# First layer norm's statistics moved to the scalar engine, activation split moved to the vector engine, edge one-hot loop unrolled

A Trainium2 kernel in raw Bass, reviewed for correctness before it was run.

## The reference

~~~python
import numpy as np
import jax
import jax.numpy as jnp
def _softmax(x, axis=-1):
    return jax.nn.softmax(x, axis=axis)
def _gelu(x):
    return jax.nn.gelu(x, approximate=True)
def _silu(x):
    return jax.nn.silu(x)
def _sigmoid(x):
    return jax.nn.sigmoid(x)
def _layernorm(x, axis=-1, eps=1e-05):
    m = jnp.mean(x, axis=axis, keepdims=True)
    v = jnp.var(x, axis=axis, keepdims=True)
    return (x - m) / jnp.sqrt(v + eps)
def _scatter_add(tgt, idx, src, axis=0):
    return tgt.at[idx].add(src)
def _segment_sum(src, seg, n):
    return jax.ops.segment_sum(src, seg, n)
kernel_name = 'mk_gps_d1_gnn_r32_6d92fe'
def setup_inputs(seed: int=0):
    np.random.seed(seed)
    _w = jnp.asarray
    def _rec_inputs():
        import jax
        import jax.numpy as jnp
        _gk = jax.random.key(seed)
        x = -0.0003019 + 1 * jax.random.normal(jax.random.fold_in(_gk, 1), (625, 1024), jnp.float32)
        src = jax.random.randint(jax.random.fold_in(_gk, 2), (10000,), 0, 625, jnp.int32)
        dst = jax.random.randint(jax.random.fold_in(_gk, 3), (10000,), 0, 625, jnp.int32)
        _o = jnp.argsort(dst, stable=True)
        src = src[_o]
        dst = dst[_o]
        return (x, src, dst)
    x, src, dst = _rec_inputs()
    def _L0_gnn_setup():
        import jax, jax.numpy as jnp
        import numpy as np
        N, IN_FEAT, OUT_FEAT, HEADS, E = (625, 1024, 256, 4, 10000)
        NEG_SLOPE = 0.2
        key = jax.random.key(seed)
        k1, k2, k3, k4, k5, k6 = jax.random.split(key, 6)
        h = jax.random.normal(k1, (N, IN_FEAT), dtype=jnp.float32)
        src = jax.random.randint(k2, (E,), 0, N, dtype=jnp.int32)
        dst = jax.random.randint(k3, (E,), 0, N, dtype=jnp.int32)
        W = jax.random.normal(k4, (HEADS, IN_FEAT, OUT_FEAT), dtype=jnp.float32) * (1.0 / np.sqrt(IN_FEAT))
        a_l = jax.random.normal(k5, (HEADS, OUT_FEAT), dtype=jnp.float32) * (1.0 / np.sqrt(OUT_FEAT))
        a_r = jax.random.normal(k6, (HEADS, OUT_FEAT), dtype=jnp.float32) * (1.0 / np.sqrt(OUT_FEAT))
        return {'h': h, 'W': W, 'a_l': a_l, 'a_r': a_r, 'src': src, 'dst': dst}
    _L0_gnn_all = _L0_gnn_setup()
    _L0_gnn_in = {k: v for k, v in _L0_gnn_all.items() if k in ('W', 'a_l', 'a_r')}
    del _L0_gnn_all
    def _L0_mix_setup():
        import jax, jax.numpy as jnp
        import numpy as np
        B, S, D_MODEL, N_HEADS = (4, 256, 1024, 16)
        D_K = D_MODEL // N_HEADS
        key = jax.random.key(seed)
        k1, k2, k3 = jax.random.split(key, 3)
        x = jax.random.normal(k1, (B, S, D_MODEL), dtype=jnp.float32)
        w_qkv = jax.random.normal(k2, (D_MODEL, 3 * D_MODEL), dtype=jnp.float32) * (1.0 / np.sqrt(D_MODEL))
        w_o = jax.random.normal(k3, (D_MODEL, D_MODEL), dtype=jnp.float32) * (1.0 / np.sqrt(D_MODEL))
        return {'x': x, 'w_qkv': w_qkv, 'w_o': w_o}
    _L0_mix_all = _L0_mix_setup()
    _L0_mix_in = {k: v for k, v in _L0_mix_all.items() if k in ('w_qkv', 'w_o')}
    del _L0_mix_all
    def _L0_ffn_setup():
        import jax, jax.numpy as jnp
        import numpy as np
        IN_FEATURES = 1024
        OUT_FEATURES = 1024
        B, S = (8, 128)
        key = jax.random.key(seed)
        kx, kw = jax.random.split(key)
        x = jax.random.normal(kx, (B, S, IN_FEATURES), dtype=jnp.float32)
        weight = jax.random.normal(kw, (OUT_FEATURES, IN_FEATURES), dtype=jnp.float32) * 0.1
        bias = jnp.zeros((OUT_FEATURES,), dtype=jnp.float32)
        return {'x': x, 'weight': weight, 'bias': bias}
    _L0_ffn_all = _L0_ffn_setup()
    _L0_ffn_in = {k: v for k, v in _L0_ffn_all.items() if k in ('weight', 'bias')}
    del _L0_ffn_all
    return {'x': x, 'src': src, 'dst': dst, 'L0_gnn_W': _L0_gnn_in['W'], 'L0_gnn_a_l': _L0_gnn_in['a_l'], 'L0_gnn_a_r': _L0_gnn_in['a_r'], 'L0_mix_w_qkv': _L0_mix_in['w_qkv'], 'L0_mix_w_o': _L0_mix_in['w_o'], 'L0_ffn_weight': _L0_ffn_in['weight'], 'L0_ffn_bias': _L0_ffn_in['bias']}
def reference(x, src, dst, L0_gnn_W, L0_gnn_a_l, L0_gnn_a_r, L0_mix_w_qkv, L0_mix_w_o, L0_ffn_weight, L0_ffn_bias):
    import jax
    import jax.numpy as jnp
    def _L0_gnn_ref(h, W, a_l, a_r, src, dst):
        import jax, jax.numpy as jnp
        import numpy as np
        N, IN_FEAT, OUT_FEAT, HEADS, E = (625, 1024, 256, 4, 10000)
        NEG_SLOPE = 0.2
        z = jnp.einsum('ni,hif->nhf', h, W)
        el = jnp.einsum('nhf,hf->nh', z, a_l)
        er = jnp.einsum('nhf,hf->nh', z, a_r)
        e = jax.nn.leaky_relu(el[src] + er[dst], NEG_SLOPE)
        m = jax.ops.segment_max(e, dst, num_segments=N)
        ex = jnp.exp(e - m[dst])
        s = jax.ops.segment_sum(ex, dst, num_segments=N)
        alpha = ex / s[dst]
        out = jax.ops.segment_sum(alpha[:, :, None] * z[src], dst, num_segments=N)
        return out.reshape(N, HEADS * OUT_FEAT)
    def _L0_mix_ref(x, w_qkv, w_o):
        import jax, jax.numpy as jnp
        import numpy as np
        B, S, D_MODEL, N_HEADS = (4, 256, 1024, 16)
        D_K = D_MODEL // N_HEADS
        b, s, dm = x.shape
        h, d = (N_HEADS, D_K)
        qkv = (x @ w_qkv).reshape(b, s, 3, h, d)
        q, k, v = (qkv[:, :, 0], qkv[:, :, 1], qkv[:, :, 2])
        q = jax.nn.elu(q) + 1.0
        k = jax.nn.elu(k) + 1.0
        kv = jnp.einsum('bnhd,bnhf->bhdf', k, v)
        k_sum = k.sum(axis=1)
        numerator = jnp.einsum('bnhd,bhdf->bnhf', q, kv)
        denominator = jnp.einsum('bnhd,bhd->bnh', q, k_sum)[..., None] + 1e-06
        attn = (numerator / denominator).reshape(b, s, dm)
        return attn @ w_o
    def _L0_ffn_ref(x, weight, bias):
        import jax, jax.numpy as jnp
        import numpy as np
        IN_FEATURES = 1024
        OUT_FEATURES = 1024
        B, S = (8, 128)
        w_scale = jnp.mean(jnp.abs(weight))
        q_weight = jnp.sign(weight) * (jnp.abs(weight) > 0.5 * w_scale).astype(weight.dtype)
        i_scale = jnp.max(jnp.abs(x)) / 127.0
        q_input = jnp.clip(jnp.round(x / i_scale), -128.0, 127.0)
        out = jnp.einsum('bsk,ok->bso', q_input, q_weight) * w_scale * i_scale
        out = out + bias
        return out
    xn = _layernorm(x, axis=-1)
    x = x + _L0_gnn_ref(xn, L0_gnn_W, L0_gnn_a_l, L0_gnn_a_r, src, dst) + _L0_mix_ref(xn[None], L0_mix_w_qkv, L0_mix_w_o)[0]
    x = x + _L0_ffn_ref(_layernorm(x, axis=-1)[None], L0_ffn_weight, L0_ffn_bias)[0]
    return x
_drawn_inputs = setup_inputs
def setup_inputs(seed=0):
    import zlib
    import numpy as np
    out = dict(_drawn_inputs(seed))
    spreads = {'L0_ffn_bias': (0.0, 0.1)}
    factors = {}
    for name, (base, spread) in spreads.items():
        noise = np.random.default_rng([zlib.crc32(name.encode()), seed]).standard_normal(out[name].shape)
        drawn = base * np.exp(spread * noise) if base else spread * noise
        out[name] = jnp.asarray(drawn.astype(out[name].dtype))
    for name, factor in factors.items():
        out[name] = (out[name] * factor).astype(out[name].dtype)
    return out
~~~

## The kernel before

This version passed the check below.

Parts that the change does not touch are left out, as marked.

~~~python
import concourse.bass as bass
from concourse import mybir
from contextlib import ExitStack
def gps_layer(nc, x, edges, a_lr, weights, ffn_weights, bias, out):
    f32, f32r, bf16 = mybir.dt.float32, mybir.dt.float32r, mybir.dt.bfloat16
    f16, i16, i32, fp8 = mybir.dt.float16, mybir.dt.int16, mybir.dt.int32, mybir.dt.float8e4
    ALU, ACT = mybir.AluOpType, mybir.ActivationFunctionType
    AX = mybir.AxisListType
    ds = bass.ds
    N, D = x.shape
    P = 125
    NT = N // P
    KT = D // 128
    HEADS, F = 4, 256
    CH = 512
    DK, PAIR = 64, 128
    NPAIR = D // PAIR
    HP = NPAIR // 2
    E = edges.shape[1]
    ET = E // P
    SEG = ET // NT
    RING = SEG // 2
    STATS = 8
    QUAD = 4
    HALF = (N + 1) // 2 + 1
    NPAD = 2 * ((N + 1) // 2)
    BASE = 4096
    GROUP_SEGS = [(0, 1), (2, 3), (4,)]
    NG = len(GROUP_SEGS)
    assert max(len(g) for g in GROUP_SEGS) * SEG * P < BASE and NT * P == N and ET * P == E
    MAGIC = 12582912.0
    NEG = -1.0e38
    NEG_FLOOR = -4.0e37
    SLOPE, LN_EPS, DEN_EPS = 0.2, 1e-5, 1e-6
    Z_CH, KV_CH = 2, 4
    N1 = N // 2 // 2 * 2
    HALVES = [(slice(0, N1), slice(0, N1)), (slice(N1 - N % 2, N), slice(N1, N))]
    ELS = 4
    RQ = (Z_CH + KV_CH) * KT
    UPS = 2 * NT
    NU = D // CH * KT
    ctx = ExitStack()
    with ctx:
        base = (nc.sbuf_base + 31) // 32 * 32
        AREA = 60480
        RAW, WHI, WLO = 126016, 134208, 142400
        KVO, CNT, MSK, ELB, GAT = 150592, 154752, 161024, 167296, 172320
        PHI, TERN, TMP, FRAW, IOTA, END = 174752, 184992, 193184, 203424, 207520, 208800
        ctx.enter_context(nc.sbuf_tensor("arena", [128, END], mybir.dt.uint8))
        def at(name, shape, dtype, offset):
            return nc.alloc_sbuf_tensor_at(name, shape, dtype, offset=base + offset)
        def sb(name, shape, dtype=f32):
            return ctx.enter_context(nc.sbuf_tensor(name, shape, dtype))
        x_sb = at("x_sb", [P, NT, D], f32, 0)
        act_hi = at("act_hi", [128, KT, N], f32r, 20480)
        act_lo = at("act_lo", [128, KT, N], f32r, 40480)
        z_hi = at("z_hi", [P, NT, D], f32r, AREA)
        z_lo = at("z_lo", [P, NT, D], f32r, AREA + 20480)
        k_sb = at("k_sb", [P, NT, CH], f32, AREA + 40960)
        v_sb = at("v_sb", [P, NT, HP, PAIR + 1], f32, AREA + 51200)
        onehot_dst = at("onehot_dst", [P, RING, NPAD], bf16, AREA)
        onehot_src = at("onehot_src", [P, RING, HALF], bf16, AREA + 20032)
        csum = at("csum", [P, NT, HALF], f32, AREA + 32768)
        row_t_sb = at("row_t_sb", [128, 2, 4, P], f32, AREA + 40960)
        alr = at("alr", [P, 2, D], f32, AREA + 48512)
        edge_i = at("edge_i", [P, 2, ET], i32, AREA + 56704)
        half_i = at("half_i", [P, 2, ET], i32, AREA + 57344)
        dst_f = at("dst_f", [P, ET], f32, AREA + 57984)
        src_half = at("src_half", [P, ET], f32, AREA + 58304)
        src_worth = at("src_worth", [P, ET], f32, AREA + 58624)
        wo_hi = at("wo_hi", [128, KT, D], f32r, AREA)
        wo_lo = at("wo_lo", [128, KT, D], f32r, AREA + 32768)
        w_raw = at("w_raw", [128, QUAD, CH], f32, RAW)
        w_hi = at("w_hi", [128, QUAD, CH], f32r, WHI)
        w_lo = at("w_lo", [128, QUAD, CH], f32r, WLO)
        tern = at("tern", [128, KT, D], fp8, TERN)
# ... lines 77 to 87 left out
        pt_lo = at("pt_lo", [P, NT, P], f32r, GAT + 17632)
        diag = at("diag", [P, 2, NT, P], f32, FRAW)
        quant_rows = at("quant_rows", [P, 2, D], bf16, AREA)
        junk = at("junk", [P, ELS, F], f32, GAT)
        centred = at("centred", [P, NT, D], f32, RAW)
        f_raw = at("f_raw", [128, 2, CH], f32, FRAW)
        above = at("above", [128, 2, CH], fp8, IOTA)
        bias_sb = at("bias_sb", [P, D], f32, PHI)
        quant_t = at("quant_t", [128, 2, KT, 128], bf16, PHI + 4096)
        tmp = at("tmp", [P, NT, CH], f32, TMP)
        unpack = at("unpack", [P, NT, HALF], f32, TMP)
        rows = at("rows", [P, 2, D], f32, TMP)
        iota = at("iota", [P, NPAD], f16, IOTA)
        ident = sb("ident", [128, 128])
        ident_bf = sb("ident_bf", [128, 128], bf16)
        ones = sb("ones", [128, 128])
        zeros = sb("zeros", [P, CH], f16)
        bn = sb("bn", [P, 4, 6])
        mv = sb("mv", [P, 2])
        ln = sb("ln", [P, NT, 9])
        elr = sb("elr", [P, NT, 2 * HEADS])
        sm = sb("sm", [P, UPS, 6])
        ssum = sb("ssum", [P, UPS])
        rsum = sb("rsum", [P, UPS])
        den = sb("den", [P, 2, 2 * NPAIR])
        amax = sb("amax", [P, NT])
        extremes = sb("extremes", [P, NT, 6])
        abs_sum = sb("abs_sum", [128, NU + 1])
        scales = sb("scales", [128, 8])
        ps = ctx.enter_context(nc.psum_tensor("ps", [128, 8, 512], f32))
        pt_ps = ps[:, 5:8, :].rearrange("p b (c q) -> p (b c) q", q=128)
        AGG = 7
        def sem(name):
            return ctx.enter_context(nc.semaphore(name))
        edges_in, alr_in, bias_in = sem("edges_in"), sem("alr_in"), sem("bias_in")
        row_t_in = sem("row_t_in")
        x_in = [sem(f"x_in{t}") for t in range(NT)]
        raw_in = [sem(f"raw_in{s}") for s in range(QUAD)]
        f_in = [sem(f"f_in{s}") for s in range(2)]
        consts = sem("consts")
        zeros_in = sem("zeros_in")
        kv_zero = sem("kv_zero")
        idx = sem("idx")
        oh_ready, oh_used = sem("oh_ready"), sem("oh_used")
        count_done = sem("count_done")
        bank_free = sem("bank_free")
        ln_a, ln_std = sem("ln_a"), sem("ln_std")
        row_mid, row_ready, row_t = sem("row_mid"), sem("row_ready"), sem("row_t")
        act_ready = sem("act_ready")
        up = sem("up")
        w_hi_ready, w_ready = sem("w_hi_ready"), sem("w_ready")
        w_used = sem("w_used")
        proj_done = sem("proj_done")
        z_hi_ready, z_used = sem("z_hi_ready"), sem("z_used")
        el = sem("el")
        diag_ready = sem("diag_ready")
        el_ps, el_free = sem("el_ps"), sem("el_free")
        st = sem("st")
        exps = sem("exps")
        pr = sem("pr")
        pt_done, pt_hi_ready, pt_ready = sem("pt_done"), sem("pt_hi_ready"), sem("pt_ready")
# ... lines 149 to 151 left out
        q_done, q_min, q_exp, q_ready = sem("q_done"), sem("q_min"), sem("q_exp"), sem("q_ready")
        ones_v, kv_done, kv_free = sem("ones_v"), sem("kv_done"), sem("kv_free")
        f_abs, fscale, fs_ps = sem("f_abs"), sem("fscale"), sem("fs_ps")
        f_above, f_tern = sem("f_above"), sem("f_tern")
        num_done, at_den, at_rec, attn_ready = sem("num_done"), sem("at_den"), sem("at_rec"), sem("attn_ready")
        attn_t, attn_hi, attn_lo = sem("attn_t"), sem("attn_hi"), sem("attn_lo")
        wo_done, x1, centred_in = sem("wo_done"), sem("x1"), sem("centred_in")
        ln_b, ln_p = sem("ln_b"), sem("ln_p")
        gm, gm_ps = sem("gm"), sem("gm_ps")
        held, quant, rounded = sem("held"), sem("quant"), sem("rounded")
        quant_ps, quant_ready = sem("quant_ps"), sem("quant_ready")
        biased, ffn_done, y_ready, stored = sem("biased"), sem("ffn_done"), sem("y_ready"), sem("stored")
        LNS, LNB = 9, 10
        PARTS = [(0, CH), (CH, D)]
        LAST_PARTS = [(0, CH), (CH, CH + CH // 2), (CH + CH // 2, D)]
        NUNIT = HEADS * NT
        UNIT_STEPS = [5, 6, 7, 9, 10, 11, 12, 13, 14, 15]
        PHI_UNIT = UNIT_STEPS.index(KT + 1)
        EL_STEP = 1
        def unit(u):
            return u // NT, u % NT
        def stream_q(i):
            return RQ + i if i < QUAD else RQ + QUAD + 2 * (i - QUAD) + 1
        def stream_o(i):
            return RQ + QUAD + 2 * i if i < NU - QUAD else RQ + NU + i
        NSTREAM = RQ + 2 * NU
        EARLY = RQ + QUAD
        PB = [3, 3, 2]
# ... lines 180 to 187 left out
        def _(sp):
            CUTS = [(0, P // 16 * 16), (P // 16 * 16, P)]
# ... lines 190 to 192 left out
            for t in range(NT):
                for lo, hi in CUTS:
                    sp.dma_start(x_sb[lo:hi, t, :], x[t * P + lo:t * P + hi, :]).then_inc(x_in[t], 16)
            for s in range(QUAD):
                sp.dma_start(w_raw[:, s, :], weights[s]).then_inc(raw_in[s], 16)
# ... lines 198 to 211 left out
            QA = EARLY // QUAD + 1
# ... lines 213 to 231 left out
            for t in range(NT):
                for i, (lo, hi) in enumerate(parts_of(t)):
                    sp.wait_ge(y_ready, 2 * t + i + 1)
                    for r0, r1 in CUTS:
                        sp.dma_start(out[t * P + r0:t * P + r1, lo:hi], x_sb[r0:r1, t, lo:hi]).then_inc(stored, 16)
            sp.wait_ge(stored, 2 * 16 * (2 * NT + 1))
        @block.gpsimd
        def _(pool):
            pool.memset(zeros[:], 0.0).then_inc(zeros_in, 1)
            pool.iota(iota[:], [[1, NPAD]], base=0, channel_multiplier=0,
                      allow_small_or_imprecise_dtypes=True).then_inc(consts, 1)
            pool.memset(ones[:], 1.0).then_inc(consts, 1)
            pool.memset(ident[:], 0.0).then_inc(consts, 1)
            pool.wait_ge(consts, 3)
            pool.affine_select(out=ident[:], in_=ident[:], compare_op=ALU.not_equal, fill=1.0, base=0,
                               pattern=[[-1, 128]], channel_multiplier=1).then_inc(consts, 1)
            pool.memset(kv_blocks[:], 0.0).then_inc(kv_zero, 1)
            def lo_quad(q):
                for s in range(QUAD):
                    pool.wait_ge(w_hi_ready, q * QUAD + (s + 1))
                    pool.tensor_tensor(w_lo[:, s, :], w_raw[:, s, :], w_hi[:, s, :].bitcast(f32),
                                       ALU.subtract).then_inc(w_ready, 1)
            lo_quad(0)
            for t in range(NT):
                for b in range(2):
                    pool.wait_ge(row_t_in, 2 * t + b + 1)
                    sl = (slice(None), slice(4 * b, 4 * b + 4), slice(t * P, (t + 1) * P))
                    pool.tensor_tensor(act_lo[sl], row_t_sb[:, b, :, :], act_hi[sl].bitcast(f32),
                                       ALU.subtract).then_inc(act_ready, 1)
            with pool.Fori(1, EARLY // QUAD) as q:
                lo_quad(q)
            def lo_q(i):
                pool.wait_ge(w_hi_ready, stream_q(i) + 1)
                pool.tensor_tensor(w_lo[:, i % QUAD, :], w_raw[:, stream_q(i) % QUAD, :],
                                   w_hi[:, i % QUAD, :].bitcast(f32), ALU.subtract).then_inc(w_ready, 1)
            def lo_o(i):
                c, k = i // KT, i % KT
                pool.wait_ge(w_hi_ready, stream_o(i) + 1)
                pool.tensor_tensor(wo_lo[:, k, c * CH:(c + 1) * CH], w_raw[:, stream_o(i) % QUAD, :],
                                   wo_hi[:, k, c * CH:(c + 1) * CH].bitcast(f32),
                                   ALU.subtract).then_inc(w_ready, 1)
            for i in range(NU):
                lo_o(i)
                if i + QUAD < NU:
                    lo_q(i + QUAD)
            pool.wait_ge(bias_in, 2 * 16)
            for t in range(NT):
                pool.wait_ge(centred_in, t + 1)
                pool.tensor_tensor(x_sb[:, t, :], x_sb[:, t, :], bias_sb[:], ALU.add).then_inc(biased, 1)
        @block.scalar
        def _(act):
            def hi_unit(slot):
                act.activation(w_hi[:, slot, :], w_raw[:, slot, :], ACT.Copy).then_inc(w_hi_ready, 1)
            def row(t):
                act.wait_ge(ln_a, LNS * t + 5)
                act.activation(ln[:, t, 1:2], ln[:, t, 0:1], ACT.Sqrt).then_inc(ln_std, 1)
                if t >= 2:
                    act.wait_ge(row_t, 2 * (t - 1))
                act.activation(rows[:, t % 2, :], x_sb[:, t, :], ACT.Identity, bias=ln[:, t, 7:8]).then_inc(row_mid, 1)
                act.wait_ge(row_mid, t + 1)
                act.wait_ge(ln_a, LNS * (t + 1))
                act.activation(rows[:, t % 2, :], rows[:, t % 2, :], ACT.Identity, scale=ln[:, t, 6:7])\
                   .then_inc(row_ready, 1)
            def split_rows(t):
                for b in range(2):
                    src = pt_ps[:, 4 * b:4 * b + 4, :P]
                    act.wait_ge(row_t, 2 * t + b + 1)
                    act.activation(act_hi[:, 4 * b:4 * b + 4, t * P:(t + 1) * P], src, ACT.Copy)
                    if t >= 1:
                        act.wait_ge(act_ready, 2 * (t - 1) + b + 1)
                    act.activation(row_t_sb[:, b, :, :], src, ACT.Copy).then_inc(row_t_in, 1)
            def copy_counts(g):
                for nt in range(NT):
                    act.wait_ge(count_done, g * NT + nt + 1)
                    act.activation(packed[:, g, nt, :], ps[:P, nt, :HALF], ACT.Copy).then_inc(bank_free, 1)
            def abs_of(pair):
                for u in (2 * pair, 2 * pair + 1):
                    act.wait_ge(f_in[u % 2], 16 * (u // 2 + 1))
                    act.activation(f_raw[:, u % 2, :], f_raw[:, u % 2, :], ACT.Abs,
                                   accum_out=abs_sum[:, u:u + 1]).then_inc(f_abs, 1)
            row(0)
            for s in range(QUAD):
                act.wait_ge(raw_in[s], 16)
                hi_unit(s)
            row(1)
            abs_of(0)
            for t in range(NT):
                split_rows(t)
                if t + 2 < NT:
                    abs_of(t * 2 + 1)
                    row(t + 2)
                    abs_of(t * 2 + 2)
                elif t + 2 == NT:
                    abs_of(NU // 2 - 1)
                if t in (0, 2):
                    copy_counts(t // 2)
            copy_counts(2)
            def step_split(ci, k, q):
                s = k % QUAD
                act.wait_ge(raw_in[s], q * 16 + 16)
                if k < KT - 1:
                    act.wait_ge(w_used, ci * (KT - 1) + (k + 1))
                else:
                    act.wait_ge(proj_done, ci * NT + NT)
                hi_unit(s)
            with act.Fori(0, Z_CH) as c:
                for k in range(KT - 1):
                    step_split(c, k, c * 2 + (k // QUAD + 1))
                for nt in range(NT):
                    act.wait_ge(proj_done, c * NT + (nt + 1))
                    act.wait_ge(z_used, c * NT + (nt + 1))
                    act.activation(tmp[:, nt, :], ps[:P, nt, :], ACT.Copy).then_inc(bank_free, 1)
                step_split(c, KT - 1, c * 2 + 2)
                for nt in range(NT):
                    act.wait_ge(bank_free, (c + NG) * NT + (nt + 1))
                    act.activation(z_hi[:, nt, ds(c * CH, CH)], tmp[:, nt, :], ACT.Copy).then_inc(z_hi_ready, 1)
            def copy_k(j):
                for nt in range(NT):
                    act.wait_ge(proj_done, (j * 2 + Z_CH) * NT + (nt + 1))
                    act.wait_ge(k_ready, j * NT + (nt + 1))
                    act.activation(tmp[:, nt, :], ps[:P, nt, :], ACT.Copy).then_inc(bank_free, 1)
            def exp_k(j):
                for nt in range(NT):
                    act.wait_ge(k_min, j * NT + (nt + 1))
                    act.activation(k_sb[:, nt, :], k_sb[:, nt, :], ACT.Exp).then_inc(k_exp, 1)
            def exps_of(u, un):
# ... lines 358 to 360 left out
                act.activation(exp_a[:], score[:, b, :], ACT.Exp, bias=sm[:, u, 2:3]).then_inc(exps, 1)
                act.activation(exp_b[:], score[:, b, :], ACT.Exp, bias=sm[:, u, 3:4], scale=SLOPE).then_inc(exps, 1)
            with act.Fori(0, 2) as j:
                for g in range(2 * KT):
                    if g == EL_STEP + 1:
                        act.wait_ge(el_ps, j * 2 + 2)
                        for a in range(2):
                            act.activation(el_rows[:, a, :].rearrange("p (c q) -> p c q", q=P),
                                           pt_ps[:P, a * NT:(a + 1) * NT, :P], ACT.Copy).then_inc(el_free, 1)
                        exps_of(0, j * UPS)
                    if g in UNIT_STEPS:
                        u = UNIT_STEPS.index(g)
                        act.wait_ge(pt_done, j * UPS + (u + 1))
                        act.wait_ge(agg_done, j * UPS + (u + 1))
                        act.activation(pt_hi[:], pt_ps[:P, 0:NT, :P], ACT.Copy).then_inc(pt_hi_ready, 1)
                        if u + 1 < UPS:
                            exps_of(u + 1, j * UPS + (u + 1))
                    if g == KT - 1:
                        copy_k(j)
                    elif g == 2 * KT - 1:
                        for nt in range(NT):
# ... lines 382 to 384 left out
                            act.activation(v_sb[:, nt, :, 0:PAIR],
                                           ps[:P, nt, :].rearrange("p (r f) -> p r f", f=PAIR),
                                           ACT.Copy).then_inc(bank_free, 1)
                    ci = j * 2 + (Z_CH + g // KT)
                    step_split(ci, g % KT, ci * 2 + (g % KT // QUAD + 1))
                    if g == KT - 1:
                        exp_k(j)
            def hi_at(dst, pos):
                act.wait_ge(raw_in[pos % QUAD], 16 * (pos // QUAD + 1))
                act.activation(dst, w_raw[:, pos % QUAD, :], ACT.Copy).then_inc(w_hi_ready, 1)
            def hi_q(i):
                if i + QUAD < NU:
# ... lines 397 to 405 left out
            def attn_hi_part(t, b):
                act.wait_ge(attn_t, 2 * t + b + 1)
                act.activation(act_hi[:, 4 * b:4 * b + 4, t * P:(t + 1) * P],
                               ps[:, 4 + b, :].rearrange("p (c q) -> p c q", q=128)[:, :, :P],
                               ACT.Copy).then_inc(attn_hi, 1)
            act.wait_ge(agg_done, NUNIT + 1)
            act.wait_ge(kv_done, 2 * 2 + 1)
# ... lines 413 to 419 left out
            def second_ln(t):
                act.wait_ge(ln_b, LNB * t + 2)
                act.activation(ln[:, t, 1:2], ln[:, t, 0:1], ACT.Sqrt).then_inc(ln_std, 1)
                act.wait_ge(ln_b, LNB * t + 5)
                act.activation(centred[:, t, :], x_sb[:, t, :], ACT.Identity, bias=ln[:, t, 7:8]).then_inc(centred_in, 1)
            for t in range(NT):
                if t > 0:
# ... lines 427 to 431 left out
            def round_rows(t, h):
# ... lines 433 to 435 left out
                act.activation(quant_rows[:, t % 2, h * CH:(h + 1) * CH], rows[:, t % 2, h * CH:(h + 1) * CH],
                               ACT.Copy, bias=-MAGIC).then_inc(rounded, 1)
            def copy_quant_t(t, b):
                act.wait_ge(quant_ps, 2 * t + b + 1)
                if t >= 2:
                    act.wait_ge(ffn_done, 2 * (t - 1))
                act.activation(quant_t[:, t % 2, 4 * b:4 * b + 4, :P],
                               quant_bank(b).rearrange("p (c q) -> p c q", q=128)[:, :, :P],
                               ACT.Copy).then_inc(quant_ready, 1)
            act.wait_ge(ln_b, LNB * NT)
            act.activation(ident_bf[:], ident[:], ACT.Copy).then_inc(rounded, 1)
            for h in range(2):
                round_rows(0, h)
# ... lines 449 to 455 left out
        def _(dve):
            def rstd_step(i, c, signal, n, stride=1):
                if i > 0:
                    dve.wait_ge(signal, n + stride * (i - 1) + 1)
                if i == 0:
                    dve.reciprocal(c[:, 2:3], c[:, 1:2]).then_inc(signal, 1)
                elif i == 1:
                    dve.scalar_tensor_tensor(c[:, 3:4], c[:, 2:3], c[:, 0:1], c[:, 2:3],
                                             ALU.mult, ALU.mult).then_inc(signal, 1)
                elif i == 2:
                    dve.tensor_scalar(c[:, 4:5], c[:, 3:4], -0.5, 1.5, ALU.mult, ALU.add).then_inc(signal, 1)
                else:
                    dve.tensor_tensor(c[:, 6:7], c[:, 4:5], c[:, 2:3], ALU.mult).then_inc(signal, 1)
            dve.wait_ge(edges_in, 2 * 16)
            dve.tensor_copy(dst_f[:], edge_i[:, 1, :]).then_inc(idx, 1)
            dve.tensor_scalar(half_i[:, 0, :], edge_i[:, 0, :], 1, None, ALU.arith_shift_right).then_inc(idx, 1)
            dve.tensor_scalar(half_i[:, 1, :], edge_i[:, 0, :], 1, None, ALU.bitwise_and).then_inc(idx, 1)
            dve.wait_ge(idx, 3)
            dve.tensor_copy(src_half[:], half_i[:, 0, :]).then_inc(idx, 1)
            dve.tensor_scalar(src_worth[:], half_i[:, 1, :], float(BASE - 1), 1.0, ALU.mult, ALU.add).then_inc(idx, 1)
            dve.wait_ge(idx, 5)
            dve.wait_ge(consts, 4)
            def onehots(n, s):
                dve.wait_ge(oh_used, n * SEG + (s + 1))
                dve.tensor_scalar(onehot_dst[:, s % RING, :], iota[:], dst_f[:, ds(n * SEG + s, 1)], None,
                                  ALU.is_equal).then_inc(oh_ready, 1)
                dve.tensor_scalar(onehot_src[:, s % RING, :], iota[:, :HALF], src_half[:, ds(n * SEG + s, 1)],
                                  src_worth[:, ds(n * SEG + s, 1)], ALU.is_equal, ALU.mult).then_inc(oh_ready, 1)
            def statistics(n, step):
                row = x_sb[:, ds(n, 1), :].rearrange("p a d -> p (a d)")
                c = ln[:, ds(n, 1), :].rearrange("p a d -> p (a d)")
                if step < 2:
                    if step == 0:
                        for a in ([n] if isinstance(n, int) else range(2, NT)):
                            dve.wait_ge(x_in[a], 2 * 16)
                    dve.bn_stats(bn[:, step, :], row[:, step * CH:(step + 1) * CH]).then_inc(ln_a, 1)
                elif step == 2:
                    dve.bn_aggr(mv[:], bn[:, :2, :].rearrange("p a b -> p (a b)")).then_inc(ln_a, 1)
                elif step == 3:
                    dve.wait_ge(ln_a, n * LNS + 3)
                    dve.tensor_scalar(c[:, 0:1], mv[:, 1:2], LN_EPS, None, ALU.add).then_inc(ln_a, 1)
                    dve.tensor_scalar(c[:, 7:8], mv[:, 0:1], -1.0, None, ALU.mult).then_inc(ln_a, 1)
                else:
                    if step == 4:
                        dve.wait_ge(ln_std, n + 1)
                    rstd_step(step - 4, c, ln_a, n * LNS + 5)
            def segment(n, rows_at):
                for s in range(SEG):
                    steps = [(t, s - first) for t, first in rows_at if 0 <= s - first < STATS]
                    for t, step in steps:
                        if step == 2:
                            dve.wait_ge(ln_a, t * LNS + 2)
                    onehots(n, s)
                    for t, step in steps:
                        statistics(t, step)
            segment(0, [(0, 0), (1, 8)])
            with dve.Fori(1, NT - 1) as n:
                segment(n, [(n + 1, 4)])
            segment(NT - 1, [])
            dve.wait_ge(f_abs, NU)
            dve.reduce_sum(abs_sum[:, NU:NU + 1], abs_sum[:, :NU], axis=AX.X).then_inc(fscale, 1)
            dve.wait_ge(row_t, 2 * NT)
            ups = 0
            dve.wait_ge(bank_free, NG * NT)
            for g in range(NG):
                pk, un, cs = packed[:, g, :, :], unpack[:], csum[:]
                dve.tensor_scalar(un, pk, -BASE / 2.0 + 48.0, 1.0 / BASE, ALU.add, ALU.mult).then_inc(up, 1)
                ups += 1
                dve.wait_ge(up, ups)
                dve.tensor_scalar(un, un, MAGIC, MAGIC, ALU.add, ALU.subtract).then_inc(up, 1)
                ups += 1
                dve.wait_ge(up, ups)
                dve.scalar_tensor_tensor(pk, un, -float(BASE), pk, ALU.mult, ALU.add).then_inc(up, 1)
                if g == 0:
                    dve.tensor_copy(cs, un).then_inc(up, 1)
                elif g < NG - 1:
                    dve.tensor_tensor(cs, cs, un, ALU.add).then_inc(up, 1)
                else:
                    dve.tensor_tensor(counts[:, :, 1:NPAD:2], cs[:, :, :NPAD // 2], un[:, :, :NPAD // 2],
                                      ALU.add).then_inc(up, 1)
                ups += 2
                dve.wait_ge(up, ups)
            for g in range(1, NG - 1):
                dve.tensor_tensor(packed[:, 0, :, :], packed[:, 0, :, :], packed[:, g, :, :], ALU.add).then_inc(up, 1)
                ups += 1
                dve.wait_ge(up, ups)
            dve.tensor_tensor(counts[:, :, 0:NPAD:2], packed[:, 0, :, :NPAD // 2],
                              packed[:, NG - 1, :, :NPAD // 2], ALU.add).then_inc(up, 1)
            ups += 1
            dve.wait_ge(up, ups)
            dve.tensor_scalar(no_edge[:], counts[:], 0.0, NEG, ALU.is_equal, ALU.mult).then_inc(up, 1)
            ups += 1
            dve.wait_ge(up, ups)
# ... lines 549 to 551 left out
            def take_z(c):
                for nt in range(NT):
                    for a in range(2):
                        for side in range(2):
# ... lines 556 to 559 left out
                            dve.scalar_tensor_tensor(
                                out=junk[:, 2 * a + side, :], in0=tmp[:, nt, a * F:(a + 1) * F], scalar=1.0,
                                in1=alr[:, side, c * CH + a * F:c * CH + (a + 1) * F], op0=ALU.mult, op1=ALU.mult,
                                accum_out=elr[:, nt, col:col + 1]).then_inc(el, 1)
                    dve.wait_ge(el, (c * NT + nt) * ELS + (ELS + 1))
                    dve.wait_ge(z_hi_ready, c * NT + (nt + 1))
                    dve.tensor_tensor(z_lo[:, nt, c * CH:(c + 1) * CH], tmp[:, nt, :],
                                      z_hi[:, nt, c * CH:(c + 1) * CH].bitcast(f32), ALU.subtract).then_inc(z_used, 1)
            def diagonals(j):
                for a in range(2):
# ... lines 570 to 572 left out
                    dve.tensor_tensor(diag[:, a, :, :],
                                      ident[:P, :P].rearrange("p (a q) -> p a q", a=1).broadcast_to([P, NT, P]),
                                      elr[:, :, col:col + 1].broadcast_to([P, NT, P]), ALU.mult).then_inc(diag_ready, 1)
            take_z(0)
            dve.wait_ge(fs_ps, 1)
            dve.tensor_scalar(scales[:, 0:1], ps[:, 7, 0:1], 1.0 / (D * D), None, ALU.mult).then_inc(fscale, 1)
            diagonals(0)
            dve.wait_ge(fscale, 2)
            dve.tensor_scalar(scales[:, 1:2], scales[:, 0:1], 0.5, None, ALU.mult).then_inc(fscale, 1)
            dve.tensor_scalar(scales[:, 2:3], scales[:, 0:1], -0.5, None, ALU.mult).then_inc(fscale, 1)
            dve.wait_ge(fscale, 4)
            take_z(1)
# ... lines 585 to 589 left out
            def phi_min(j, nt):
                dve.wait_ge(bank_free, (j * 2 + (Z_CH + NG)) * NT + (nt + 1))
                dve.tensor_scalar(k_sb[:, nt, :], tmp[:, nt, :], 0.0, None, ALU.min).then_inc(k_min, 1)
            def phi_end(j, nt):
                dve.wait_ge(k_exp, j * NT + (nt + 1))
# ... lines 595 to 727 left out
            def second_ln(t):
# ... lines 729 to 750 left out
                dve.tensor_scalar(c[:, 0:1], mv[:, 1:2], LN_EPS, None, ALU.add).then_inc(ln_b, 1)
                dve.tensor_scalar(c[:, 7:8], mv[:, 0:1], -1.0, None, ALU.mult).then_inc(ln_b, 1)
                minimum(t, np_ - 1)
                dve.wait_ge(ln_b, n + 3)
                dve.wait_ge(ln_std, NT + t + 1)
                rstd_step(0, c, ln_b, n + 3, 2)
                dve.wait_ge(x1, 3 * (2 * t + np_))
                dve.tensor_scalar(extremes[:, t, :2 * np_], extremes[:, t, :2 * np_], c[:, 7:8], None,
                                  ALU.add).then_inc(ln_b, 1)
                rstd_step(1, c, ln_b, n + 3, 2)
                dve.wait_ge(ln_b, n + 5)
# ... lines 762 to 767 left out
                if t == 0:
                    dve.tensor_tensor(amax[:, 0:1], c[:, 8:9], c[:, 6:7], ALU.mult).then_inc(ln_b, 1)
                else:
                    dve.scalar_tensor_tensor(amax[:, t:t + 1], c[:, 8:9], c[:, 6:7], amax[:, t - 1:t],
                                             ALU.mult, ALU.max).then_inc(ln_b, 1)
            attention(0, [2])
            attn_split(0, 1)
# ... lines 775 to 784 left out
            dve.wait_ge(gm, 1)
            dve.tensor_scalar(scales[:P, 3:4], scales[:P, 6:7], 1.0 / 127.0, None, ALU.mult).then_inc(gm, 1)
            dve.wait_ge(gm, 2)
            dve.reciprocal(scales[:P, 4:5], scales[:P, 3:4]).then_inc(gm, 1)
            dve.wait_ge(gm, 3)
            dve.tensor_scalar(ln[:, :, 5], ln[:, :, 6], scales[:P, 4:5], None, ALU.mult).then_inc(gm, 1)
            dve.wait_ge(gm, 4)
            def quantise(t):
                for step, h in [(0, 0), (1, 0), (0, 1), (1, 1)] if t == 0 else [(0, 0), (0, 1), (1, 0), (1, 1)]:
                    half = slice(h * CH, (h + 1) * CH)
                    if step == 0:
                        dve.wait_ge(centred_in, t + 1)
                        dve.tensor_scalar(rows[:, t % 2, half], centred[:, t, half],
                                          ln[:, t, 5:6], 127.0, ALU.mult, ALU.min).then_inc(held, 1)
                    else:
                        dve.wait_ge(held, 2 * t + h + 1)
                        dve.tensor_scalar(rows[:, t % 2, half], rows[:, t % 2, half],
                                          -128.0, MAGIC, ALU.max, ALU.add).then_inc(quant, 1)
            def finish(t):
                dve.wait_ge(biased, t + 1)
                for i, (lo, hi) in enumerate(parts_of(t)):
                    dve.wait_ge(ffn_done, 2 * t + i + 1)
                    dve.scalar_tensor_tensor(x_sb[:, t, lo:hi], ps[:P, part_bank(t, i), :hi - lo],
                                             scales[:P, 5:6], x_sb[:, t, lo:hi],
                                             ALU.mult, ALU.add).then_inc(y_ready, 1)
            quantise(0)
            dve.scalar_tensor_tensor(scales[:P, 5:6], scales[:P, 3:4], -1.0, scales[:P, 0:1],
                                     ALU.mult, ALU.mult).then_inc(gm, 1)
            quantise(1)
            dve.wait_ge(gm, 5)
# ... lines 815 to 820 left out
        def _(pe):
            def three_pass(dst, a, b, first, last):
                pe.matmul(dst, a[0], b[0], start=first, stop=False)
                pe.matmul(dst, a[0], b[1], start=False, stop=False)
                return pe.matmul(dst, a[1], b[0], start=False, stop=last)
            def keep_clock(n):
                for _ in range(n):
                    pe.matmul(ps[:P, 5, :], zeros[:, :P], zeros[:], start=True, stop=True)
            def row_transposes(n):
                pe.wait_ge(row_ready, n + 1)
                for b in range(2):
                    if n > 0:
                        pe.wait_ge(row_t_in, 2 * (n - 1) + b + 1)
                    for c in range(4):
                        last = pe.transpose(pt_ps[:, 4 * b + c, :P],
                                            rows[:, n % 2, (4 * b + c) * 128:(4 * b + c + 1) * 128], ident[:P, :P])
                    last.then_inc(row_t, 1)
            def edge_tiles(q, opens=False):
                for s in range(RING):
                    pe.wait_ge(oh_ready, q * (2 * RING) + (2 * s + 2))
                    for nt in range(NT):
                        if opens and s == 0 and q > 0:
                            pe.wait_ge(bank_free, (g - 1) * NT + nt + 1)
                        last = pe.matmul(ps[:P, nt, :HALF], onehot_dst[:, s, nt * P:(nt + 1) * P],
                                         onehot_src[:, s, :], start=opens and s == 0, stop=False)
# ... lines 846 to 850 left out
            for g, segs in enumerate(GROUP_SEGS):
# ... lines 852 to 862 left out
                for nt in range(NT):
                    pe.matmul(ps[:P, nt, :2], zeros[:, :P], zeros[:, :2], start=False, stop=True)\
                      .then_inc(count_done, 1)
            pe.wait_ge(act_ready, 2 * NT)
            def step(ci, k, unit_no, slot):
                pe.wait_ge(w_ready, unit_no)
                for nt in range(NT):
# ... lines 870 to 1084 left out
def kernel(x, src, dst, L0_gnn_W, L0_gnn_a_l, L0_gnn_a_r, L0_mix_w_qkv, L0_mix_w_o, L0_ffn_weight, L0_ffn_bias):
# ... lines 1086 to 1094 left out
    args = [nc.dram_tensor(k, v.shape, mybir.dt.from_np(v.dtype), kind="ExternalInput").ap()
            for k, v in arrays.items()]
    out = nc.dram_tensor("out_0", x.shape, mybir.dt.float32, kind="ExternalOutput").ap()
# ... lines 1098 to 1101 left out
~~~

## The change

The change rebalances the opening phase, in which the vector engine builds edge one-hots while the rows are normalised. The scalar engine now computes each row's mean and centred sum of squares with accumulating activations, which leaves the vector engine only the variance and the Newton step. The vector engine takes the low part of the transposed activations straight from PSUM, which removes the staging copy `row_t_sb` and the GpSimd pass. GpSimd's weight splits start only after all one-hots are built, and the one-hot loop is fully unrolled with the small steps slotted at fixed edge indices.

~~~diff
--- before.py
+++ after.py
@@ -19,9 +19,8 @@
     E = edges.shape[1]
     ET = E // P
     SEG = ET // NT
     RING = SEG // 2
-    STATS = 8
     QUAD = 4
     HALF = (N + 1) // 2 + 1
     NPAD = 2 * ((N + 1) // 2)
     BASE = 4096
@@ -60,9 +59,8 @@
         v_sb = at("v_sb", [P, NT, HP, PAIR + 1], f32, AREA + 51200)
         onehot_dst = at("onehot_dst", [P, RING, NPAD], bf16, AREA)
         onehot_src = at("onehot_src", [P, RING, HALF], bf16, AREA + 20032)
         csum = at("csum", [P, NT, HALF], f32, AREA + 32768)
-        row_t_sb = at("row_t_sb", [128, 2, 4, P], f32, AREA + 40960)
         alr = at("alr", [P, 2, D], f32, AREA + 48512)
         edge_i = at("edge_i", [P, 2, ET], i32, AREA + 56704)
         half_i = at("half_i", [P, 2, ET], i32, AREA + 57344)
         dst_f = at("dst_f", [P, ET], f32, AREA + 57984)
@@ -96,8 +94,9 @@
         quant_t = at("quant_t", [128, 2, KT, 128], bf16, PHI + 4096)
         tmp = at("tmp", [P, NT, CH], f32, TMP)
         unpack = at("unpack", [P, NT, HALF], f32, TMP)
         rows = at("rows", [P, 2, D], f32, TMP)
+        row_junk = at("row_junk", [P, D], bf16, TMP + 8192)
         iota = at("iota", [P, NPAD], f16, IOTA)
         ident = sb("ident", [128, 128])
         ident_bf = sb("ident_bf", [128, 128], bf16)
         ones = sb("ones", [128, 128])
@@ -119,9 +118,8 @@
         AGG = 7
         def sem(name):
             return ctx.enter_context(nc.semaphore(name))
         edges_in, alr_in, bias_in = sem("edges_in"), sem("alr_in"), sem("bias_in")
-        row_t_in = sem("row_t_in")
         x_in = [sem(f"x_in{t}") for t in range(NT)]
         raw_in = [sem(f"raw_in{s}") for s in range(QUAD)]
         f_in = [sem(f"f_in{s}") for s in range(2)]
         consts = sem("consts")
@@ -131,9 +129,11 @@
         oh_ready, oh_used = sem("oh_ready"), sem("oh_used")
         count_done = sem("count_done")
         bank_free = sem("bank_free")
         ln_a, ln_std = sem("ln_a"), sem("ln_std")
+        row_sum, row_neg, row_sq = sem("row_sum"), sem("row_neg"), sem("row_sq")
         row_mid, row_ready, row_t = sem("row_mid"), sem("row_ready"), sem("row_t")
+        act_hi_in = sem("act_hi_in")
         act_ready = sem("act_ready")
         up = sem("up")
         w_hi_ready, w_ready = sem("w_hi_ready"), sem("w_ready")
         w_used = sem("w_used")
@@ -160,9 +160,9 @@
         gm, gm_ps = sem("gm"), sem("gm_ps")
         held, quant, rounded = sem("held"), sem("quant"), sem("rounded")
         quant_ps, quant_ready = sem("quant_ps"), sem("quant_ready")
         biased, ffn_done, y_ready, stored = sem("biased"), sem("ffn_done"), sem("y_ready"), sem("stored")
-        LNS, LNB = 9, 10
+        LNS, LNB = 5, 10
         PARTS = [(0, CH), (CH, D)]
         LAST_PARTS = [(0, CH), (CH, CH + CH // 2), (CH + CH // 2, D)]
         NUNIT = HEADS * NT
         UNIT_STEPS = [5, 6, 7, 9, 10, 11, 12, 13, 14, 15]
@@ -250,16 +250,10 @@
                 for s in range(QUAD):
                     pool.wait_ge(w_hi_ready, q * QUAD + (s + 1))
                     pool.tensor_tensor(w_lo[:, s, :], w_raw[:, s, :], w_hi[:, s, :].bitcast(f32),
                                        ALU.subtract).then_inc(w_ready, 1)
-            lo_quad(0)
-            for t in range(NT):
-                for b in range(2):
-                    pool.wait_ge(row_t_in, 2 * t + b + 1)
-                    sl = (slice(None), slice(4 * b, 4 * b + 4), slice(t * P, (t + 1) * P))
-                    pool.tensor_tensor(act_lo[sl], row_t_sb[:, b, :, :], act_hi[sl].bitcast(f32),
-                                       ALU.subtract).then_inc(act_ready, 1)
-            with pool.Fori(1, EARLY // QUAD) as q:
+            pool.wait_ge(oh_ready, 2 * ET)
+            with pool.Fori(0, EARLY // QUAD) as q:
                 lo_quad(q)
             def lo_q(i):
                 pool.wait_ge(w_hi_ready, stream_q(i) + 1)
                 pool.tensor_tensor(w_lo[:, i % QUAD, :], w_raw[:, stream_q(i) % QUAD, :],
@@ -281,26 +275,32 @@
         @block.scalar
         def _(act):
             def hi_unit(slot):
                 act.activation(w_hi[:, slot, :], w_raw[:, slot, :], ACT.Copy).then_inc(w_hi_ready, 1)
-            def row(t):
-                act.wait_ge(ln_a, LNS * t + 5)
-                act.activation(ln[:, t, 1:2], ln[:, t, 0:1], ACT.Sqrt).then_inc(ln_std, 1)
+            def row_mean(t):
+                act.wait_ge(x_in[t], 2 * 16)
+                act.activation(row_junk[:], x_sb[:, t, :], ACT.Identity, accum_out=ln[:, t, 8:9]).then_inc(row_sum, 1)
+                act.wait_ge(row_sum, t + 1)
+                act.activation(ln[:, t, 7:8], ln[:, t, 8:9], ACT.Copy, scale=-1.0 / D).then_inc(row_neg, 1)
+            def row_square(t):
                 if t >= 2:
                     act.wait_ge(row_t, 2 * (t - 1))
+                act.wait_ge(row_neg, t + 1)
                 act.activation(rows[:, t % 2, :], x_sb[:, t, :], ACT.Identity, bias=ln[:, t, 7:8]).then_inc(row_mid, 1)
                 act.wait_ge(row_mid, t + 1)
+                act.activation(row_junk[:], rows[:, t % 2, :], ACT.Square, accum_out=ln[:, t, 5:6]).then_inc(row_sq, 1)
+            def row_root(t):
+                act.wait_ge(ln_a, LNS * t + 1)
+                act.activation(ln[:, t, 1:2], ln[:, t, 0:1], ACT.Sqrt).then_inc(ln_std, 1)
+            def row_scale(t):
                 act.wait_ge(ln_a, LNS * (t + 1))
                 act.activation(rows[:, t % 2, :], rows[:, t % 2, :], ACT.Identity, scale=ln[:, t, 6:7])\
                    .then_inc(row_ready, 1)
-            def split_rows(t):
+            def split_hi(t):
                 for b in range(2):
-                    src = pt_ps[:, 4 * b:4 * b + 4, :P]
                     act.wait_ge(row_t, 2 * t + b + 1)
-                    act.activation(act_hi[:, 4 * b:4 * b + 4, t * P:(t + 1) * P], src, ACT.Copy)
-                    if t >= 1:
-                        act.wait_ge(act_ready, 2 * (t - 1) + b + 1)
-                    act.activation(row_t_sb[:, b, :, :], src, ACT.Copy).then_inc(row_t_in, 1)
+                    act.activation(act_hi[:, 4 * b:4 * b + 4, t * P:(t + 1) * P], pt_ps[:, 4 * b:4 * b + 4, :P],
+                                   ACT.Copy).then_inc(act_hi_in, 1)
             def copy_counts(g):
                 for nt in range(NT):
                     act.wait_ge(count_done, g * NT + nt + 1)
                     act.activation(packed[:, g, nt, :], ps[:P, nt, :HALF], ACT.Copy).then_inc(bank_free, 1)
@@ -308,19 +308,28 @@
                 for u in (2 * pair, 2 * pair + 1):
                     act.wait_ge(f_in[u % 2], 16 * (u // 2 + 1))
                     act.activation(f_raw[:, u % 2, :], f_raw[:, u % 2, :], ACT.Abs,
                                    accum_out=abs_sum[:, u:u + 1]).then_inc(f_abs, 1)
-            row(0)
+            row_mean(0)
+            row_square(0)
+            row_mean(1)
+            row_root(0)
+            row_square(1)
+            row_scale(0)
             for s in range(QUAD):
                 act.wait_ge(raw_in[s], 16)
                 hi_unit(s)
-            row(1)
+            row_root(1)
+            row_scale(1)
             abs_of(0)
             for t in range(NT):
-                split_rows(t)
+                split_hi(t)
                 if t + 2 < NT:
+                    row_mean(t + 2)
+                    row_square(t + 2)
                     abs_of(t * 2 + 1)
-                    row(t + 2)
+                    row_root(t + 2)
+                    row_scale(t + 2)
                     abs_of(t * 2 + 2)
                 elif t + 2 == NT:
                     abs_of(NU // 2 - 1)
                 if t in (0, 2):
@@ -476,43 +485,37 @@
             dve.wait_ge(idx, 5)
             dve.wait_ge(consts, 4)
             def onehots(n, s):
                 dve.wait_ge(oh_used, n * SEG + (s + 1))
-                dve.tensor_scalar(onehot_dst[:, s % RING, :], iota[:], dst_f[:, ds(n * SEG + s, 1)], None,
+                e = n * SEG + s
+                dve.tensor_scalar(onehot_dst[:, s % RING, :], iota[:], dst_f[:, e:e + 1], None,
                                   ALU.is_equal).then_inc(oh_ready, 1)
-                dve.tensor_scalar(onehot_src[:, s % RING, :], iota[:, :HALF], src_half[:, ds(n * SEG + s, 1)],
-                                  src_worth[:, ds(n * SEG + s, 1)], ALU.is_equal, ALU.mult).then_inc(oh_ready, 1)
-            def statistics(n, step):
-                row = x_sb[:, ds(n, 1), :].rearrange("p a d -> p (a d)")
-                c = ln[:, ds(n, 1), :].rearrange("p a d -> p (a d)")
-                if step < 2:
-                    if step == 0:
-                        for a in ([n] if isinstance(n, int) else range(2, NT)):
-                            dve.wait_ge(x_in[a], 2 * 16)
-                    dve.bn_stats(bn[:, step, :], row[:, step * CH:(step + 1) * CH]).then_inc(ln_a, 1)
-                elif step == 2:
-                    dve.bn_aggr(mv[:], bn[:, :2, :].rearrange("p a b -> p (a b)")).then_inc(ln_a, 1)
-                elif step == 3:
-                    dve.wait_ge(ln_a, n * LNS + 3)
-                    dve.tensor_scalar(c[:, 0:1], mv[:, 1:2], LN_EPS, None, ALU.add).then_inc(ln_a, 1)
-                    dve.tensor_scalar(c[:, 7:8], mv[:, 0:1], -1.0, None, ALU.mult).then_inc(ln_a, 1)
-                else:
-                    if step == 4:
-                        dve.wait_ge(ln_std, n + 1)
-                    rstd_step(step - 4, c, ln_a, n * LNS + 5)
-            def segment(n, rows_at):
-                for s in range(SEG):
-                    steps = [(t, s - first) for t, first in rows_at if 0 <= s - first < STATS]
-                    for t, step in steps:
-                        if step == 2:
-                            dve.wait_ge(ln_a, t * LNS + 2)
-                    onehots(n, s)
-                    for t, step in steps:
-                        statistics(t, step)
-            segment(0, [(0, 0), (1, 8)])
-            with dve.Fori(1, NT - 1) as n:
-                segment(n, [(n + 1, 4)])
-            segment(NT - 1, [])
+                dve.tensor_scalar(onehot_src[:, s % RING, :], iota[:, :HALF], src_half[:, e:e + 1],
+                                  src_worth[:, e:e + 1], ALU.is_equal, ALU.mult).then_inc(oh_ready, 1)
+            def variance(t):
+                dve.wait_ge(row_sq, t + 1)
+                dve.tensor_scalar(ln[:, t, 0:1], ln[:, t, 5:6], 1.0 / D, LN_EPS, ALU.mult, ALU.add).then_inc(ln_a, 1)
+            def split_lo(t, b):
+                sl = (slice(None), slice(4 * b, 4 * b + 4), slice(t * P, (t + 1) * P))
+                dve.wait_ge(act_hi_in, 2 * t + b + 1)
+                dve.tensor_tensor(act_lo[sl], pt_ps[:, 4 * b:4 * b + 4, :P], act_hi[sl].bitcast(f32),
+                                  ALU.subtract).then_inc(act_ready, 1)
+            VAR_AT = [8, SEG - 1] + [t * SEG for t in range(2, NT)]
+            RSTD_AT = [11, SEG + 6] + [t * SEG + 2 for t in range(2, NT)]
+            LO_AT = [(t + 1) * SEG + 11 for t in range(NT - 1)]
+            for e in range(ET):
+                onehots(e // SEG, e % SEG)
+                for t in range(NT):
+                    if e == VAR_AT[t]:
+                        variance(t)
+                    if 0 <= e - RSTD_AT[t] < 4:
+                        if e == RSTD_AT[t]:
+                            dve.wait_ge(ln_std, t + 1)
+                        rstd_step(e - RSTD_AT[t], ln[:, t, :], ln_a, LNS * t + 1)
+                    if t < NT - 1 and e in (LO_AT[t], LO_AT[t] + 2):
+                        split_lo(t, (e - LO_AT[t]) // 2)
+            for b in range(2):
+                split_lo(NT - 1, b)
             dve.wait_ge(f_abs, NU)
             dve.reduce_sum(abs_sum[:, NU:NU + 1], abs_sum[:, :NU], axis=AX.X).then_inc(fscale, 1)
             dve.wait_ge(row_t, 2 * NT)
             ups = 0
@@ -829,9 +832,9 @@
             def row_transposes(n):
                 pe.wait_ge(row_ready, n + 1)
                 for b in range(2):
                     if n > 0:
-                        pe.wait_ge(row_t_in, 2 * (n - 1) + b + 1)
+                        pe.wait_ge(act_ready, 2 * (n - 1) + b + 1)
                     for c in range(4):
                         last = pe.transpose(pt_ps[:, 4 * b + c, :P],
                                             rows[:, n % 2, (4 * b + c) * 128:(4 * b + c + 1) * 128], ident[:P, :P])
                     last.then_inc(row_t, 1)
~~~

## The check

The check is the build for the chip, then a run in the instruction-level simulator with its race detector on. The run must end, and the outputs must be finite and agree with the reference within bounds. The ways it can end:

A. it passes
B. a data race: two accesses to the same memory (SBUF, PSUM or DRAM) that nothing orders, a PSUM bank conflict among them
C. a semaphore race: a wait that different increments can meet, or an increment or clear that is not ordered with a wait and can change what the wait sees
D. deadlock or hang: instructions wait on each other for ever, whether the build finds the cycle, the simulator stops, or the run times out
E. NaN or inf turns up in an output or on the way
F. wrong values: finite, but they differ from the reference by more than the check allows
G. a read of memory that was never written or still holds another tile's data, or an access out of bounds
H. the build refuses the kernel: no space, an operand or instruction that the hardware rules do not allow, or a check of the builder such as low-precision accumulation
I. the chip stops the program with an error

## The review, before the run

**`row_junk`, the least trusted place.** It is one [P, D] bf16 buffer of 2048 bytes at TMP+8192, exactly the space left after `rows`. Only ACT writes it, and nothing reads it.
- Mean to square of one row is ordered by `act.wait_ge(row_sum, t + 1)`.
- From row 1 on, square(t) to the next mean is ordered by `row_root`. It waits for `ln_a`, which DVE raises only after `dve.wait_ge(row_sq, t + 1)`.
- The opening order differs: `row_mean(0)`, `row_square(0)`, `row_mean(1)`, `row_root(0)`. The Square of row 0 writes all of `row_junk` and increments `row_sq`. The next ACT instruction, after only `act.wait_ge(x_in[1], 2*16)`, writes all of `row_junk` again.
- ACT does not observe `row_sq` ≥ 1 until `row_root(0)`, one call later. These two full-width writes are therefore ordered only by queue position.

The old code avoids this pattern. `take_z` gives its four discarded outputs four slots (`junk[:, 2 * a + side, :]`). It then waits on `el` before the slots come round again, though `z_lo` needs nothing from `el`. That suggests same-engine overlapping writes need a semaphore under this check. The values would be harmless, but the detector may report the pair.

**Semaphore counts.**
- `ln_a` gets one increment from `variance` and four from `rstd_step`, matching LNS = 5. Row t's variance brings it to 5t+1 and its rstd to 5t+5.
- Rows do not interleave: variance at 8, 15, 32, 48, 64; rstd at 11–14, 22–25, 34–37, 50–53, 66–69.
- `act_ready` still totals 10. `oh_ready` totals 160, which meets GpSimd's `2 * ET`.

**Deadlock.**
- The old DVE waited for `ln_std` of row 2 at edge 24, and that needed `split_rows(0)`. So the PE's first transposes come after at most 25 edge steps.
- If the later transposes keep that spacing, `LO_AT` = 27, 43, 59, 75 is late enough.
- Group 1 opens after step 32 and waits for `copy_counts(0)`, which follows `row_scale(2)` and edge 37. With an eight-slot ring DVE can reach edge 39.
- Group 2 needs edge 69, and DVE can reach 71.
- One risk is hidden. `w_ready` for the first quad now waits for all one-hots. If SP waits on it before the `f_raw` loads, `abs_of` starves and a cycle closes. Those SP lines are not shown.

**PSUM.**
- Row halves b=0 and b=1 occupy banks 5 and 6. ACT reads a bank, then DVE reads it after `act_hi_in`, then PE overwrites it after `act_ready`. The same bank is never shared in flight.
- `split_lo` has one PSUM input, in0. That respects the rule on the Trainium skill's "PSUM — Partial Sum Buffer" page that a vector instruction takes at most one.
- `keep_clock` writes bank 5; its call sites are hidden, though the old code gave it no separate guard either.

**Other orderings found safe.**
- The Identity write of `rows` precedes its Square read through `row_mid`. In-place scaling follows `ln_a`, which implies `row_sq`. Reuse at t ≥ 2 waits for `row_t`.
- The `ln` columns 8, 7, 5, 0, 1, 6 each have a semaphore between writer and reader.
- DVE no longer waits on `x_in`, but it inherits that order through ACT's `row_sq`.
- `unpack` is 6280 bytes and does not reach `row_junk`. `tmp` does, much later.

**Numerics.** Two-pass variance is sound, `c0` is variance plus epsilon as before, and the accumulators are fp32. ScalarE computes internally in fp32 per the skill's "ScalarE: Activation LUTs" page, so the bf16 discarded output should not degrade the sums.

A 0.37, B 0.43, C 0.02, D 0.10, E 0.01, F 0.03, G 0.01, H 0.03, I 0.00

Forecast: B

## The result

The version failed with a data race.

~~~text
RaceCondition: Single-core race (core 0)
WRITE(row_junk_94) without proper synchronization with prior op WRITE(row_junk_94) which is Activation instruction #4, but this WRITE is only synchronized with Activation instructions through #3.
Prior Instruction I-464 : ACT Activation wait:S[row_mid]>=1 out=[dt.bfloat16@row_junk_94_set:[[1024, 125], [1, 1024]], dt.float32@ln_set+5:[[45, 125], [1, 1]]] in=[dt.float32@rows_93_set:[[2048, 125], [1, 1024]], 0, 1, 0] func=ActivationFunctionType.Square  update:S[row_sq]++1
Current Instruction I-466 : ACT Activation wait:S[x_in1]>=32 out=[dt.bfloat16@row_junk_94_set:[[1024, 125], [1, 1024]], dt.float32@ln_set+17:[[45, 125], [1, 1]]] in=[dt.float32@x_sb_49_set+1024:[[5120, 125], [1, 1024]], 0, 1, 0] func=ActivationFunctionType.Identity  update:S[row_sum]++1
~~~

## The repair

A later version passed the same check. Against the failing version:

~~~diff
--- before.py
+++ after.py
@@ -272,27 +272,29 @@
             for t in range(NT):
                 pool.wait_ge(centred_in, t + 1)
                 pool.tensor_tensor(x_sb[:, t, :], x_sb[:, t, :], bias_sb[:], ALU.add).then_inc(biased, 1)
         @block.scalar
         def _(act):
             def hi_unit(slot):
                 act.activation(w_hi[:, slot, :], w_raw[:, slot, :], ACT.Copy).then_inc(w_hi_ready, 1)
             def row_mean(t):
                 act.wait_ge(x_in[t], 2 * 16)
-                act.activation(row_junk[:], x_sb[:, t, :], ACT.Identity, accum_out=ln[:, t, 8:9]).then_inc(row_sum, 1)
+                if t >= 2:
+                    act.wait_ge(row_t, 2 * (t - 1))
+                act.activation(rows[:, t % 2, :], x_sb[:, t, :], ACT.Identity, accum_out=ln[:, t, 8:9]).then_inc(row_sum, 1)
                 act.wait_ge(row_sum, t + 1)
                 act.activation(ln[:, t, 7:8], ln[:, t, 8:9], ACT.Copy, scale=-1.0 / D).then_inc(row_neg, 1)
             def row_square(t):
-                if t >= 2:
-                    act.wait_ge(row_t, 2 * (t - 1))
                 act.wait_ge(row_neg, t + 1)
                 act.activation(rows[:, t % 2, :], x_sb[:, t, :], ACT.Identity, bias=ln[:, t, 7:8]).then_inc(row_mid, 1)
                 act.wait_ge(row_mid, t + 1)
+                if t > 0:
+                    act.wait_ge(row_sq, t)
                 act.activation(row_junk[:], rows[:, t % 2, :], ACT.Square, accum_out=ln[:, t, 5:6]).then_inc(row_sq, 1)
             def row_root(t):
                 act.wait_ge(ln_a, LNS * t + 1)
                 act.activation(ln[:, t, 1:2], ln[:, t, 0:1], ACT.Sqrt).then_inc(ln_std, 1)
             def row_scale(t):
                 act.wait_ge(ln_a, LNS * (t + 1))
                 act.activation(rows[:, t % 2, :], rows[:, t % 2, :], ACT.Identity, scale=ln[:, t, 6:7])\
                    .then_inc(row_ready, 1)
             def split_hi(t):
~~~

## Which parts matter

Each of these was run through the same check:

- only the part of the repair at lines 281 to 281 (from `act.activation(row_junk[:], x_sb[:, t, :], ACT.Identity, accum_out=ln[`) of the failing version: passed the check
- only the part of the repair at lines 285 to 286 (from `if t >= 2:`) of the failing version: failed with a data race, as before
- only the part of the repair at lines 290 to 290 (from `act.activation(row_junk[:], rows[:, t % 2, :], ACT.Square, accum_out=l`) of the failing version: failed with a data race, as before

## Why

The fault lies in the opening calls of the scalar engine. `row_junk` is a single [P, D] bf16 buffer, and two kinds of activation write all of it: `row_mean`, with `accum_out=ln[:, t, 8:9]`, and the last line of `row_square`, with `accum_out=ln[:, t, 5:6]`. The calls begin `row_mean(0)`, `row_square(0)`, `row_mean(1)`, `row_root(0)`.

Counting the activations in that order:
- #1 is the Identity of `row_mean(0)`, which writes `row_junk` and raises `row_sum`.
- #2 is the Copy into `ln` column 7, after `act.wait_ge(row_sum, t + 1)`.
- #3 is the centring Identity into `rows`, which raises `row_mid`.
- #4 is the Square, after `act.wait_ge(row_mid, t + 1)`, which writes `row_junk` and raises `row_sq`.
- #5 is the Identity of `row_mean(1)`, which writes `row_junk` again.

The only wait between #4 and #5 is `act.wait_ge(x_in[t], 2 * 16)`, which concerns a DMA. The last ACT completion that ACT has observed is therefore #3, through `row_mid`. This is what the tool says: the prior write is "Activation instruction #4", and the current one "is only synchronized with Activation instructions through #3". The operands confirm the rows. `ln_set+5` is row 0, column 5. `ln_set+17` is row 1, column 8, since 9 + 8 = 17. `x_sb_49_set+1024` is row 1 of `x_sb`.

The wait that would have ordered the pair comes one call too late. `row_root(0)` waits for `ln_a` ≥ 1, and DVE raises that only after `dve.wait_ge(row_sq, t + 1)`. For later rows `row_root(t)` falls between Square t and the next mean, so only the opening order has the gap.

The run of parts shows that the change at line 281 is enough. It sends the discarded output of `row_mean` to `rows[:, t % 2, :]`. The Square becomes the only writer of `row_junk`, so #5 no longer touches the bytes of #4. The new target is ordered too: the later centring write of the same `rows` slot waits for `row_neg`, which follows `row_sum`. This is a cure, because the unordered pair no longer exists.

The same part also adds a `row_t` wait in `row_mean` for t ≥ 2. From the code that wait looks already met, since `split_hi(t)` has waited for `row_t` ≥ 2t + 2 before `row_mean(t + 2)`. Line 281 without it was not run.

The other two parts do not remove this fault, and each alone failed as before. Deleting the `row_t` wait in `row_square` only completes its move to `row_mean`. The added `act.wait_ge(row_sq, t)` stands before the Square, after the `row_mean(t)` that races. With line 281 in place it is also redundant, because `row_root(t - 1)` precedes `row_square(t)` and implies `row_sq` ≥ t.

Two other fixes follow from the message, both not run: waiting for `row_sq` ≥ t in `row_mean` for t > 0, or giving the two outputs separate buffers.

## On a chip

Probably only the checker objects: nothing reads `row_junk`, and the sums go to different columns of `ln`, so the order of the two writes cannot change a result. This rests on the code and on the skill's "PSUM — Partial Sum Buffer" page, which calls the ScalarE queue strict FIFO. No chip run is shown.

## The review in hindsight

The forecast was right, and the review named the exact pair before the run. The deciding step was to walk the calls in issue order rather than function by function: "The opening order differs: `row_mean(0)`, `row_square(0)`, `row_mean(1)`, `row_root(0)`." It then found that ACT does not observe `row_sq` until the following call.

The second useful step was to ask whether the check accepts queue order for overlapping writes on one engine. It answered from the existing code, where `take_z` gives its discarded outputs four slots of `junk` and waits on `el`.

It still gave A 0.37 because the values would be harmless. That was a doubt about the detector, and the trace itself was complete. The hang it left open, over `f_raw` loads and the delayed first weight quad, depended on lines not printed. The version with only line 281 changed kept that schedule and passed.

## What to carry to other kernels

When activations gain an `accum_out`, treat the discarded full-width output as a real write. Two such writes to one scratch buffer on the same engine need an observed semaphore or an explicit drain between them, because this detector does not accept queue order. Trace them in the order of the calls, since a helper that is safe in steady state can lose its ordering wait where the opening is reordered. A wait that comes after the second of the two writes does not order them. Here, giving one output another target whose other uses were already ordered removed the pair.
